# A change to a kernel

A Trainium2 kernel in Tile for eight cores. Each change is traced through the code before it is run; then its result is given, and at the end why.

## The inputs

From the reference program:

~~~python
kernel_name = 'mk_prb_d1_jaxref_r4_f7141c'
~~~

The reference program's inputs, by name, type and shape, before any split over the cores:

~~~text
L0_attn_input_tensor: bfloat16 [8, 512, 256]
L0_attn_ln_gamma: bfloat16 [256]
L0_attn_ln_beta: bfloat16 [256]
L0_attn_W_in: bfloat16 [256, 1160]
L0_attn_b_in: bfloat16 [1160]
L0_attn_A_log: bfloat16 [8]
L0_attn_D_skip: bfloat16 [8]
L0_attn_dt_bias: bfloat16 [8]
L0_attn_W_out: bfloat16 [512, 256]
L0_attn_b_out: bfloat16 [256]
L0_ffn_Wq: bfloat16 [256, 256]
L0_ffn_bq: bfloat16 [256]
L0_ffn_Wk: bfloat16 [256, 256]
L0_ffn_bk: bfloat16 [256]
L0_ffn_Wv: bfloat16 [256, 256]
L0_ffn_bv: bfloat16 [256]
L0_ffn_Wo: bfloat16 [256, 256]
L0_ffn_bo: bfloat16 [256]
L0_ffn_router_w: bfloat16 [256, 1]
L0_ffn_router_b: bfloat16 [1]
L0_ffn_W1: bfloat16 [4, 256, 1024]
L0_ffn_b1: bfloat16 [4, 1024]
L0_ffn_W2: bfloat16 [4, 1024, 256]
L0_ffn_b2: bfloat16 [4, 256]
L0_ffn_ln1_g: bfloat16 [256]
L0_ffn_ln1_b: bfloat16 [256]
L0_ffn_ln2_g: bfloat16 [256]
L0_ffn_ln2_b: bfloat16 [256]
~~~

## The kernel

This version passes the check below.

~~~python
from concourse import bass, mybir
from concourse.bass import MemoryType
BF = mybir.dt.bfloat16
F32 = mybir.dt.float32
F16 = mybir.dt.float16
I32 = mybir.dt.int32
ACT = mybir.ActivationFunctionType
OP = mybir.AluOpType
AX = mybir.AxisListType
EPS = 1e-5
def input_shard_spec():
    return {"L0_attn_input_tensor": (("core_a", "core_b", "hbm"), None, None)}
def bc(ap, dim, n):
    s = list(ap.shape)
    return ap.unsqueeze(dim).broadcast_to(s[:dim] + [n] + s[dim:])
def kernel(tc, ins, outs):
    nc = tc.nc
    V, S, T, G = nc.vector, nc.scalar, nc.tensor, nc.gpsimd
    A = {k[8:]: v for k, v in ins.items() if k.startswith("L0_attn_")}
    F = {k[7:]: v for k, v in ins.items() if k.startswith("L0_ffn_")}
    x_in = A["input_tensor"]
    import contextlib
    es = contextlib.ExitStack()
    with es:
        cst = es.enter_context(tc.tile_pool(name="cst", bufs=1))
        es_a = contextlib.ExitStack()
        pha = es_a.enter_context(tc.tile_pool(name="pha", bufs=1))
        wk = es_a.enter_context(tc.tile_pool(name="wk", bufs=2))
        def ct(shape, dt, name):
            return cst.tile(shape, dt, name=name, tag=name)
        def at(shape, dt, name):
            return pha.tile(shape, dt, name=name, tag=name)
        x_sb = ct([128, 4, 256], BF, "x_sb")
        for tb in range(4):
            nc.sync.dma_start(out=x_sb[:, tb, :], in_=x_in[0, tb * 128:(tb + 1) * 128, :])
        def load_w(name, src, eng, kd, n):
            t = (at if name in ("win", "wq", "wkk", "wv", "wout") else ct)([128, kd, n], BF, name)
            eng.dma_start(out=t[:], in_=src.rearrange("(k p) n -> p k n", p=128))
            return t
        wq = load_w("wq", F["Wq"][:, :], nc.scalar, 2, 256)
        wkk = load_w("wkk", F["Wk"][:, :], nc.scalar, 2, 256)
        vr = ct([64, 128], BF, "vr")
        def row(r, src, n):
            nc.gpsimd.dma_start(out=vr[r:r + n, :], in_=src.rearrange("(r c) -> r c", c=128))
        row(0, A["ln_gamma"][:], 2)
        row(2, A["ln_beta"][:], 2)
        row(4, A["b_in"][1024:1152], 1)
        nc.gpsimd.dma_start(out=vr[5:6, 0:64], in_=A["b_in"][1088:1152].unsqueeze(0))
        nc.gpsimd.dma_start(out=vr[5:6, 64:128], in_=A["b_in"][1024:1088].unsqueeze(0))
        row(6, F["bq"][:], 2)
        row(8, F["bk"][:], 2)
        nc.gpsimd.dma_start(out=vr[10:42, :], in_=F["b1"].rearrange("e (r c) -> (e r) c", c=128))
        def bcast(name, src, n):
            t = ct([128, n], BF, name)
            nc.sync.dma_start(out=t[:], in_=bc(src, 0, 128))
            return t
        win = load_w("win", A["W_in"][:, :], nc.sync, 2, 1160)
        wv = load_w("wv", F["Wv"][:, :], nc.scalar, 2, 256)
        bin_b = bcast("bin_b", A["b_in"][:], 1160)
        dtb_b = bcast("dtb_b", A["dt_bias"][:], 8)
        alog_b = bcast("alog_b", A["A_log"][:], 8)
        dsk_b = bcast("dsk_b", A["D_skip"][:], 8)
        bv_b = bcast("bv_b", F["bv"][:], 256)
        wo = load_w("wo", F["Wo"][:, :], nc.sync, 2, 256)
        wout = load_w("wout", A["W_out"][:, :], nc.sync, 4, 256)
        bo_b = bcast("bo_b", F["bo"][:], 256)
        bout_b = bcast("bout_b", A["b_out"][:], 256)
        g1_b = bcast("g1_b", F["ln1_g"][:], 256)
        b1l_b = bcast("b1l_b", F["ln1_b"][:], 256)
        g2_b = bcast("g2_b", F["ln2_g"][:], 256)
        b2l_b = bcast("b2l_b", F["ln2_b"][:], 256)
        rw_b = bcast("rw_b", F["router_w"].rearrange("a b -> (a b)"), 256)
        rb_b = bcast("rb_b", F["router_b"][:], 1)
        b2_b = bcast("b2_b", F["b2"].rearrange("e n -> (e n)"), 1024)
        w1 = ct([128, 4, 2, 1024], BF, "w1")
        w2 = ct([128, 4, 8, 256], BF, "w2")
        for e in range(4):
            nc.sync.dma_start(out=w1[:, e], in_=F["W1"][e].rearrange("(k p) n -> p k n", p=128))
            nc.sync.dma_start(out=w2[:, e], in_=F["W2"][e].rearrange("(k p) n -> p k n", p=128))
        one_bf = ct([128, 128], BF, "one_bf")
        V.memset(one_bf[:], 1.0)
        one_h = ct([128, 128], F16, "one_h")
        V.memset(one_h[:], 1.0)
        ident = ct([128, 128], BF, "ident")
        G.affine_select(out=ident[:], in_=one_bf[:], pattern=[[-1, 128]], compare_op=OP.is_equal, fill=0.0, base=0, channel_multiplier=1)
        tri_bf = ct([128, 128], BF, "tri_bf")
        G.affine_select(out=tri_bf[:], in_=one_bf[:], pattern=[[1, 128]], compare_op=OP.is_ge, fill=0.0, base=0, channel_multiplier=-1)
        tri_h = ct([128, 128], F16, "tri_h")
        G.affine_select(out=tri_h[:], in_=one_h[:], pattern=[[1, 128]], compare_op=OP.is_ge, fill=0.0, base=0, channel_multiplier=-1)
        u_h = ct([128, 128], F16, "u_h")
        G.affine_select(out=u_h[:], in_=one_h[:], pattern=[[-1, 128]], compare_op=OP.is_gt, fill=0.0, base=0, channel_multiplier=1)
        hm = ct([128, 8], F32, "hm")
        V.memset(hm[:], 1.0)
        G.affine_select(out=hm[:], in_=hm[:], pattern=[[-16, 8]], compare_op=OP.is_ge, fill=0.0, base=0, channel_multiplier=1)
        G.affine_select(out=hm[:], in_=hm[:], pattern=[[16, 8]], compare_op=OP.is_ge, fill=0.0, base=15, channel_multiplier=-1)
        nhalf = ct([128, 8], F32, "nhalf")
        V.memset(nhalf[:], -0.5)
        def ln_stats(src, name, n):
            st = ct([128, n, 6], F32, name + "st")
            mv = ct([128, n, 2], F32, name + "mv")
            for i in range(n):
                V.bn_stats(out=st[:, i, :], in_=src(i))
            for i in range(n):
                V.bn_aggr(out=mv[:, i, :], in_=st[:, i, :])
            return mv
        psA = es_a.enter_context(tc.tile_pool(name="psA", bufs=2, space=MemoryType.PSUM))
        psS = es_a.enter_context(tc.tile_pool(name="psS", bufs=2, space=MemoryType.PSUM))
        psO = es_a.enter_context(tc.tile_pool(name="psO", bufs=2, space=MemoryType.PSUM))
        def pA(dt=F32, n=512):
            return psA.tile([128, n], dt, name="pA", tag="pA")
        mv = ln_stats(lambda i: x_sb[:, i, :], "x", 4)
        rs = ct([128, 8], F32, "rs")
        ve = ct([128, 8], F32, "ve")
        V.tensor_scalar(out=ve[:, 0:4], in0=mv[:, :, 1], scalar1=EPS, scalar2=None, op0=OP.add)
        V.scalar_tensor_tensor(out=ve[:, 4:8], in0=ve[:, 0:4], scalar=EPS, in1=mv[:, :, 1], op0=OP.mult, op1=OP.add)
        G.tensor_tensor(out=rs[:], in0=ve[:], in1=nhalf[:], op=OP.pow)
        xn = ct([128, 4, 256], F32, "xn")
        xnb = at([128, 4, 256], BF, "xnb")
        nmb = at([128, 4, 256], BF, "nmb")
        for i in range(4):
            V.tensor_scalar(out=xnb[:, i, :], in0=x_sb[:, i, :], scalar1=mv[:, i, 0:1], scalar2=rs[:, i:i + 1], op0=OP.subtract, op1=OP.mult)
        for i in range(4):
            V.tensor_scalar(out=nmb[:, i, :], in0=x_sb[:, i, :], scalar1=mv[:, i, 0:1], scalar2=rs[:, 4 + i:5 + i], op0=OP.subtract, op1=OP.mult)
        for i in range(4):
            G.tensor_scalar(out=xn[:, i, :], in0=x_sb[:, i, :], scalar1=mv[:, i, 0:1], scalar2=rs[:, i:i + 1], op0=OP.subtract, op1=OP.mult)
        vc = ct([128, 64], F32, "vc")
        pt = pA(BF, 1024)
        T.transpose(pt[:, 0:42], vr[0:42, :], ident[0:42, 0:42])
        V.tensor_copy(out=vc[:, 0:42], in_=pt[:, 0:42])
        xT = at([128, 2, 512], BF, "xT")
        uT = at([128, 2, 512], BF, "uT")
        for kd in range(2):
            pt = pA(BF, 1024)
            for tb in range(4):
                T.transpose(pt[:, tb * 128:(tb + 1) * 128], xnb[:, tb, kd * 128:(kd + 1) * 128], ident[:])
            S.copy(out=xT[:, kd, :], in_=pt[:, 0:512])
        qT = at([128, 2, 512], BF, "qT")
        kT = at([128, 2, 512], BF, "kT")
        kz = [at([128, 512], BF, "kz%d" % h) for h in range(16)]
        vaug = at([128, 4, 16, 17], BF, "vaug")
        G.memset(vaug[:], 1.0)
        def proj_fm(dst, w, col, m):
            p = pA()
            for kd in range(2):
                T.matmul(p[:], lhsT=w[:, kd, m * 128:(m + 1) * 128], rhs=xT[:, kd, :], start=(kd == 0), stop=(kd == 1))
            return p
        for m in range(2):
            p = proj_fm(qT, wq, 6, m)
            V.tensor_scalar(out=qT[:, m, :], in0=p[:], scalar1=vc[:, 6 + m:7 + m], scalar2=0.25, op0=OP.add, op1=OP.mult)
            p = proj_fm(kT, wkk, 8, m)
            V.tensor_scalar(out=kT[:, m, :], in0=p[:], scalar1=vc[:, 8 + m:9 + m], scalar2=None, op0=OP.add)
            for h in range(m * 8, m * 8 + 8):
                V.tensor_scalar(out=kz[h][:], in0=kT[:, m, :], scalar1=hm[:, h % 8:h % 8 + 1], scalar2=None, op0=OP.mult)
        for kb in range(4):
            p = pA()
            for kd in range(2):
                T.matmul(p[:, 0:256], lhsT=xT[:, kd, kb * 128:(kb + 1) * 128], rhs=wv[:, kd, :], start=(kd == 0), stop=(kd == 1))
            V.tensor_tensor(out=vaug[:, kb, :, 0:16], in0=p[:, 0:256].rearrange("p (h d) -> p h d", d=16), in1=bv_b[:].rearrange("p (h d) -> p h d", d=16), op=OP.add)
        attn = ct([128, 4, 256], BF, "attn")
        o_sb = ct([128, 4, 16], F32, "o_rz")
        ptp = es_a.enter_context(tc.tile_pool(name="ptp", bufs=4))
        for half in range(2):
            o = [psO.tile([128, 16, 17], F32, name="o", tag="o") for _ in range(2)]
            for h in range(16):
                sc = psS.tile([128, 4, 256], F32, name="sc", tag="sc")
                for kb in range(4):
                    T.matmul(sc[:, kb, :], lhsT=kz[h][:, kb * 128:(kb + 1) * 128], rhs=qT[:, h // 8, half * 256:(half + 1) * 256], start=True, stop=True)
                pt = ptp.tile([128, 4, 256], BF, name="pt", tag="pt")
                S.activation(out=pt[:], in_=sc[:], func=ACT.Exp)
                for q in range(2):
                    for kb in range(4):
                        T.matmul(o[q][:, h, :], lhsT=pt[:, kb, q * 128:(q + 1) * 128], rhs=vaug[:, kb, h, :], start=(kb == 0), stop=(kb == 3))
            for q in range(2):
                qb = half * 2 + q
                V.reciprocal(out=o_sb[:, qb, :], in_=o[q][:, :, 16])
                V.tensor_tensor(out=attn[:, qb, :].rearrange("p (h d) -> p h d", d=16), in0=o[q][:, :, 0:16], in1=bc(o_sb[:, qb, :], 2, 16), op=OP.mult)
        for kd in range(2):
            pt = pA(BF, 1024)
            for tb in range(4):
                T.transpose(pt[:, tb * 128:(tb + 1) * 128], nmb[:, tb, kd * 128:(kd + 1) * 128], ident[:])
            V.tensor_scalar(out=uT[:, kd, :], in0=pt[:, 0:512], scalar1=vc[:, kd:kd + 1], scalar2=vc[:, 2 + kd:3 + kd], op0=OP.mult, op1=OP.add)
        wcb = at([128, 2, 128], BF, "wcb")
        G.tensor_copy(out=wcb[:, :, 0:64], in_=win[:, :, 1088:1152])
        G.tensor_copy(out=wcb[:, :, 64:128], in_=win[:, :, 1024:1088])
        btm = at([128, 4, 128], BF, "btm")
        G.memset(btm[:], 0.0)
        dtp = ct([128, 4, 8], F32, "dtp")
        dbias = ct([128, 8], F32, "dbias")
        V.tensor_tensor(out=dbias[:], in0=bin_b[:, 1152:1160], in1=dtb_b[:], op=OP.add)
        for tb in range(4):
            p = pA()
            for kd in range(2):
                T.matmul(p[:, 0:136], lhsT=uT[:, kd, tb * 128:(tb + 1) * 128], rhs=win[:, kd, 1024:1160], start=(kd == 0), stop=(kd == 1))
            V.tensor_tensor(out=dtp[:, tb, :], in0=p[:, 128:136], in1=dbias[:], op=OP.add)
            V.tensor_tensor(out=btm[:, tb, 0:64], in0=p[:, 0:64], in1=bin_b[:, 1024:1088], op=OP.add)
        dab = ct([128, 32], F32, "dab")
        dtv = ct([128, 4, 8], F32, "dtv")
        dtf = dtp[:].rearrange("p a b -> p (a b)")
        V.scalar_tensor_tensor(out=dab[:], in0=dtf, scalar=-1.0, in1=dtf, op0=OP.mult, op1=OP.min)
        S.activation(out=dab[:], in_=dab[:], func=ACT.Exp)
        S.activation(out=dab[:], in_=dab[:], func=ACT.Ln, bias=1.0)
        V.scalar_tensor_tensor(out=dtv[:].rearrange("p a b -> p (a b)"), in0=dtf, scalar=0.0, in1=dab[:], op0=OP.max, op1=OP.add)
        aneg = ct([128, 8], F32, "aneg")
        S.activation(out=aneg[:], in_=alog_b[:], func=ACT.Exp)
        dta = ct([128, 4, 8], F16, "dta")
        dtt = ct([128, 4, 8], F32, "dtt")
        V.tensor_tensor(out=dtt[:], in0=dtv[:], in1=bc(aneg[:], 1, 4), op=OP.mult)
        V.tensor_scalar(out=dta[:], in0=dtt[:], scalar1=-1.0, scalar2=-60000.0, op0=OP.mult, op1=OP.max)
        pd = pA()
        dflat = dta[:].rearrange("p a b -> p (a b)")
        T.matmul(pd[:, 0:32], lhsT=tri_h[:], rhs=dflat, start=True, stop=True)
        T.matmul(pd[:, 32:64], lhsT=u_h[:], rhs=dflat, start=True, stop=True)
        T.matmul(pd[:, 64:96], lhsT=one_h[:], rhs=dflat, start=True, stop=True)
        dec = ct([128, 3, 4, 8], F32, "dec")
        S.activation(out=dec[:].rearrange("p a b c -> p (a b c)"), in_=pd[:, 0:96], func=ACT.Exp)
        bT = at([128, 512], BF, "bT")
        cT = at([128, 512], BF, "cT")
        G.memset(bT[64:128, :], 0.0)
        p = pA()
        for kd in range(2):
            T.matmul(p[:], lhsT=win[:, kd, 1024:1152], rhs=uT[:, kd, :], start=(kd == 0), stop=(kd == 1))
        V.tensor_scalar(out=bT[0:64, :], in0=p[0:64, :], scalar1=vc[0:64, 4:5], scalar2=None, op0=OP.add)
        p = pA()
        for kd in range(2):
            T.matmul(p[:], lhsT=wcb[:, kd, :], rhs=uT[:, kd, :], start=(kd == 0), stop=(kd == 1))
        V.tensor_scalar(out=cT[:], in0=p[:], scalar1=vc[:, 5:6], scalar2=None, op0=OP.add)
        xs = at([128, 4, 512], BF, "xs")
        sz = at([128, 4, 512], BF, "sz")
        dtx = at([128, 4, 512], BF, "dtx")
        dtxe = at([128, 4, 512], BF, "dtxe")
        xd = at([128, 4, 512], BF, "xd")
        ded = ct([128, 4, 8], F32, "ded")
        V.tensor_tensor(out=ded[:], in0=dec[:, 1], in1=dtv[:], op=OP.mult)
        def hv(ap):
            return ap.rearrange("p (h d) -> p h d", d=64)
        for tb in range(4):
            p = pA()
            for kd in range(2):
                T.matmul(p[:], lhsT=uT[:, kd, tb * 128:(tb + 1) * 128], rhs=win[:, kd, 512:1024], start=(kd == 0), stop=(kd == 1))
            V.tensor_tensor(out=xs[:, tb, :], in0=p[:], in1=bin_b[:, 512:1024], op=OP.add)
            V.tensor_tensor(out=hv(dtx[:, tb, :]), in0=hv(xs[:, tb, :]), in1=bc(dtv[:, tb, :], 2, 64), op=OP.mult)
            G.tensor_tensor(out=hv(dtxe[:, tb, :]), in0=hv(xs[:, tb, :]), in1=bc(ded[:, tb, :], 2, 64), op=OP.mult)
            G.tensor_tensor(out=hv(xd[:, tb, :]), in0=hv(xs[:, tb, :]), in1=bc(dsk_b[:], 2, 64), op=OP.mult)
        for tb in range(4):
            p = pA()
            for kd in range(2):
                T.matmul(p[:], lhsT=uT[:, kd, tb * 128:(tb + 1) * 128], rhs=win[:, kd, 0:512], start=(kd == 0), stop=(kd == 1))
            zt = wk.tile([128, 512], BF, name="zt", tag="zt")
            th = wk.tile([128, 512], BF, name="th", tag="th")
            V.tensor_tensor(out=zt[:], in0=p[:], in1=bin_b[:, 0:512], op=OP.add)
            S.activation(out=th[:], in_=zt[:], func=ACT.Tanh, scale=0.5)
            V.scalar_tensor_tensor(out=sz[:, tb, :], in0=th[:], scalar=1.0, in1=zt[:], op0=OP.add, op1=OP.mult)
        yT = at([128, 4, 512], BF, "yT")
        st_bf = None
        st_f = None
        for c in range(4):
            cs = slice(c * 128, (c + 1) * 128)
            pg = pA()
            T.matmul(pg[:, 0:128], lhsT=bT[:, cs], rhs=cT[:, cs], start=True, stop=True)
            gm = wk.tile([128, 128], BF, name="gm", tag="gm")
            V.tensor_tensor(out=gm[:], in0=pg[:, 0:128], in1=tri_bf[:], op=OP.mult)
            dr = wk.tile([128, 8, 128], F16, name="dr", tag="dr")
            G.tensor_tensor(out=dr[:], in0=bc(tri_h[:], 1, 8), in1=bc(dta[:, c, :], 2, 128), op=OP.mult)
            L = wk.tile([128, 8, 128], BF, name="L", tag="L")
            for hh in range(2):
                pl = pA()
                T.matmul(pl[:], lhsT=u_h[:], rhs=dr[:, hh * 4:hh * 4 + 4, :].rearrange("p a b -> p (a b)"), start=True, stop=True)
                S.activation(out=L[:, hh * 4:hh * 4 + 4, :].rearrange("p a b -> p (a b)"), in_=pl[:], func=ACT.Exp)
            M = wk.tile([128, 8, 128], BF, name="M", tag="M")
            V.tensor_tensor(out=M[:], in0=L[:], in1=bc(gm[:], 1, 8), op=OP.mult)
            py = pA()
            for h in range(8):
                T.matmul(py[:, h * 64:(h + 1) * 64], lhsT=M[:, h, :], rhs=dtx[:, c, h * 64:(h + 1) * 64], start=True, stop=True)
            y = wk.tile([128, 512], BF, name="y", tag="y")
            V.tensor_tensor(out=y[:], in0=py[:], in1=xd[:, c, :], op=OP.add)
            if c > 0:
                pi = pA()
                T.matmul(pi[:], lhsT=cT[:, cs], rhs=st_bf[:], start=True, stop=True)
                yi = wk.tile([128, 512], BF, name="yi", tag="yi")
                V.tensor_tensor(out=hv(yi[:]), in0=hv(pi[:]), in1=bc(dec[:, 0, c, :], 2, 64), op=OP.mult)
                V.tensor_tensor(out=y[:], in0=y[:], in1=yi[:], op=OP.add)
            V.tensor_tensor(out=y[:], in0=y[:], in1=sz[:, c, :], op=OP.mult)
            pt = pA(BF, 1024)
            for j in range(4):
                T.transpose(pt[:, j * 128:(j + 1) * 128], y[:, j * 128:(j + 1) * 128], ident[:])
            V.tensor_scalar(out=yT[:, :, cs], in0=pt[:, 0:512].rearrange("p (j t) -> p j t", j=4), scalar1=0.5, scalar2=None, op0=OP.mult)
            if c < 3:
                ps = pA()
                T.matmul(ps[:], lhsT=btm[:, c, :], rhs=dtxe[:, c, :], start=True, stop=True)
                nf = wk.tile([128, 512], F32, name="st_f", tag="st_f")
                nb = wk.tile([128, 512], BF, name="st_bf", tag="st_bf")
                if st_f is None:
                    V.tensor_copy(out=nf[:], in_=ps[:])
                else:
                    tmp = wk.tile([128, 512], F32, name="sttmp", tag="sttmp")
                    G.tensor_tensor(out=hv(tmp[:]), in0=hv(st_f[:]), in1=bc(dec[:, 2, c, :], 2, 64), op=OP.mult)
                    V.tensor_tensor(out=nf[:], in0=tmp[:], in1=ps[:], op=OP.add)
                G.tensor_copy(out=nb[:], in_=nf[:])
                st_f, st_bf = nf, nb
        base = ct([128, 4, 256], F32, "base")
        xx = at([128, 4, 256], F32, "xx")
        G.tensor_tensor(out=xx[:], in0=x_sb[:], in1=xn[:], op=OP.add)
        G.tensor_tensor(out=xx[:], in0=xx[:], in1=bc(bout_b[:], 1, 4), op=OP.add)
        for tb in range(4):
            p = pA()
            for j in range(4):
                T.matmul(p[:, 0:256], lhsT=yT[:, j, tb * 128:(tb + 1) * 128], rhs=wout[:, j, :], start=(j == 0), stop=(j == 3))
            V.tensor_tensor(out=base[:, tb, :], in0=p[:, 0:256], in1=xx[:, tb, :], op=OP.add)
        es_a.close()
        phb = es.enter_context(tc.tile_pool(name="phb", bufs=1))
        def bt(shape, dt, name):
            return phb.tile(shape, dt, name=name, tag=name)
        psB = es.enter_context(tc.tile_pool(name="psB", bufs=4, space=MemoryType.PSUM))
        def pB(dt=F32, n=512):
            return psB.tile([128, n], dt, name="pB", tag="pB")
        aT = bt([128, 2, 512], BF, "aT")
        xo = bt([128, 4, 256], F32, "xo")
        G.tensor_tensor(out=xo[:], in0=xn[:], in1=bc(bo_b[:], 1, 4), op=OP.add)
        r1 = bt([128, 4, 256], F32, "r1")
        for tb in range(4):
            pt = pB(BF, 1024)
            for kd in range(2):
                T.transpose(pt[:, kd * 128:(kd + 1) * 128], attn[:, tb, kd * 128:(kd + 1) * 128], ident[:])
            V.tensor_copy(out=aT[:, :, tb * 128:(tb + 1) * 128], in_=pt[:, 0:256].rearrange("p (k t) -> p k t", k=2))
            p = pB()
            for kd in range(2):
                T.matmul(p[:, 0:256], lhsT=aT[:, kd, tb * 128:(tb + 1) * 128], rhs=wo[:, kd, :], start=(kd == 0), stop=(kd == 1))
            V.tensor_tensor(out=r1[:, tb, :], in0=p[:, 0:256], in1=xo[:, tb, :], op=OP.add)
        def layernorm(src, gam, bet, dst, name):
            m = ln_stats(lambda i: src[:, i, :], name, 4)
            v2 = ct([128, 4], F32, name + "ve")
            r = ct([128, 4], F32, name + "rs")
            V.tensor_scalar(out=v2[:], in0=m[:, :, 1], scalar1=EPS, scalar2=None, op0=OP.add)
            G.tensor_tensor(out=r[:], in0=v2[:], in1=nhalf[:, 0:4], op=OP.pow)
            for i in range(4):
                V.tensor_scalar(out=dst[:, i, :], in0=src[:, i, :], scalar1=m[:, i, 0:1], scalar2=r[:, i:i + 1], op0=OP.subtract, op1=OP.mult)
                V.tensor_tensor(out=dst[:, i, :], in0=dst[:, i, :], in1=gam[:], op=OP.mult)
                V.tensor_tensor(out=dst[:, i, :], in0=dst[:, i, :], in1=bet[:], op=OP.add)
        x1 = bt([128, 4, 256], F32, "x1")
        layernorm(r1, g1_b, b1l_b, x1, "l1")
        x1b = bt([128, 4, 256], BF, "x1b")
        V.tensor_copy(out=x1b[:], in_=x1[:])
        x1T = bt([128, 2, 512], BF, "x1T")
        for tb in range(4):
            pt = pB(BF, 1024)
            for kd in range(2):
                T.transpose(pt[:, kd * 128:(kd + 1) * 128], x1b[:, tb, kd * 128:(kd + 1) * 128], ident[:])
            V.tensor_copy(out=x1T[:, :, tb * 128:(tb + 1) * 128], in_=pt[:, 0:256].rearrange("p (k t) -> p k t", k=2))
        keys = ct([128, 4], F32, "keys")
        kj = bt([128, 4, 256], F32, "kj")
        V.tensor_tensor(out=kj[:], in0=x1[:], in1=bc(rw_b[:], 1, 4), op=OP.mult)
        V.tensor_reduce(out=keys[:], in_=kj[:], axis=AX.X, op=OP.add)
        V.tensor_scalar(out=keys[:], in0=keys[:], scalar1=rb_b[:, 0:1], scalar2=None, op0=OP.add)
        ki = ct([128, 4], I32, "ki")
        kf = ct([128, 4], F32, "kf")
        gt = ct([128, 4], F32, "gt")
        V.tensor_copy(out=ki[:], in_=keys[:])
        V.tensor_copy(out=kf[:], in_=ki[:])
        V.tensor_tensor(out=gt[:], in0=kf[:], in1=keys[:], op=OP.is_gt)
        V.tensor_tensor(out=kf[:], in0=kf[:], in1=gt[:], op=OP.subtract)
        V.tensor_copy(out=ki[:], in_=kf[:])
        V.tensor_scalar(out=ki[:], in0=ki[:], scalar1=3, scalar2=None, op0=OP.bitwise_and)
        V.tensor_copy(out=kf[:], in_=ki[:])
        msk = ct([128, 4, 4], F32, "msk")
        for e in range(4):
            V.tensor_scalar(out=msk[:, e, :], in0=kf[:], scalar1=float(e), scalar2=None, op0=OP.is_equal)
        acc = bt([128, 4, 256], F32, "acc")
        hp = es.enter_context(tc.tile_pool(name="hp", bufs=2))
        for e in range(4):
            hT = hp.tile([128, 8, 512], BF, name="hT", tag="hT")
            for f in range(8):
                p = pB()
                for kd in range(2):
                    T.matmul(p[:], lhsT=w1[:, e, kd, f * 128:(f + 1) * 128], rhs=x1T[:, kd, :], start=(kd == 0), stop=(kd == 1))
                col = vc[:, 10 + e * 8 + f:11 + e * 8 + f]
                if f % 2:
                    S.activation(out=hT[:, f, :], in_=p[:], func=ACT.Relu, bias=col)
                else:
                    V.tensor_scalar(out=hT[:, f, :], in0=p[:], scalar1=col, scalar2=0.0, op0=OP.add, op1=OP.max)
            for tb in range(4):
                p = pB()
                for f in range(8):
                    T.matmul(p[:, 0:256], lhsT=hT[:, f, tb * 128:(tb + 1) * 128], rhs=w2[:, e, f, :], start=(f == 0), stop=(f == 7))
                src = x1 if e == 0 else acc
                V.scalar_tensor_tensor(out=acc[:, tb, :], in0=p[:, 0:256], scalar=msk[:, e, tb:tb + 1], in1=src[:, tb, :], op0=OP.mult, op1=OP.add)
                V.scalar_tensor_tensor(out=acc[:, tb, :], in0=b2_b[:, e * 256:(e + 1) * 256], scalar=msk[:, e, tb:tb + 1], in1=acc[:, tb, :], op0=OP.mult, op1=OP.add)
        y2 = bt([128, 4, 256], F32, "y2")
        layernorm(acc, g2_b, b2l_b, y2, "l2")
        mine = ct([128, 4, 256], BF, "mine")
        V.tensor_tensor(out=mine[:], in0=y2[:], in1=base[:], op=OP.add)
        every = ct([128, 8, 4, 256], BF, "every")
        ev = every[:].rearrange("p r t d -> p r (t d)")
        with tc.collective(replica_groups=[list(range(8))], shared_outs=[ev], sems=1) as cc:
            (recv,) = cc.sems
            inc = cc.remote_dma_broadcast_einops(ev, mine[:].rearrange("p t d -> p (t d)"), remote_sem=recv, repeat="R p f -> S p R f")
            cc.wait_inc(recv, inc, acquire=[ev])
        for r in range(8):
            nc.sync.dma_start(out=outs[0][r].rearrange("(t p) d -> p t d", p=128), in_=every[:, r])
~~~

## The check

Each version is built for the chip and then run in the instruction-level simulator with its race detector on. The run must end, and the outputs must be finite and agree with the reference within bounds. A version can fail by a data race, a semaphore race, a deadlock, NaN or inf, wrong values, a read of memory that it has not written, or a refusal by the build. The simulator fills memory that was never written with NaN and refuses most reads of bytes that still belong to an earlier tile. Tile gives a tile its slot at its first write; tiles of one tag take their slots in the order in which the code first writes them, while other ready work may be reordered; a deadlock over slots is found when the kernel is built.

## Change 1, to the kernel above

~~~diff
--- before.py
+++ after.py
@@ -31,34 +31,36 @@
         def at(shape, dt, name):
             return pha.tile(shape, dt, name=name, tag=name)
         x_sb = ct([128, 4, 256], BF, "x_sb")
-        for tb in range(4):
-            nc.sync.dma_start(out=x_sb[:, tb, :], in_=x_in[0, tb * 128:(tb + 1) * 128, :])
         def load_w(name, src, eng, kd, n):
             t = (at if name in ("win", "wq", "wkk", "wv", "wout") else ct)([128, kd, n], BF, name)
             eng.dma_start(out=t[:], in_=src.rearrange("(k p) n -> p k n", p=128))
             return t
+        for tb in range(4):
+            (nc.sync if tb % 2 == 0 else nc.scalar).dma_start(out=x_sb[:, tb, :], in_=x_in[0, tb * 128:(tb + 1) * 128, :])
         wq = load_w("wq", F["Wq"][:, :], nc.scalar, 2, 256)
         wkk = load_w("wkk", F["Wk"][:, :], nc.scalar, 2, 256)
         vr = ct([64, 128], BF, "vr")
         def row(r, src, n):
-            nc.gpsimd.dma_start(out=vr[r:r + n, :], in_=src.rearrange("(r c) -> r c", c=128))
+            nc.sync.dma_start(out=vr[r:r + n, :], in_=src.rearrange("(r c) -> r c", c=128))
         row(0, A["ln_gamma"][:], 2)
         row(2, A["ln_beta"][:], 2)
-        row(4, A["b_in"][1024:1152], 1)
-        nc.gpsimd.dma_start(out=vr[5:6, 0:64], in_=A["b_in"][1088:1152].unsqueeze(0))
-        nc.gpsimd.dma_start(out=vr[5:6, 64:128], in_=A["b_in"][1024:1088].unsqueeze(0))
         row(6, F["bq"][:], 2)
         row(8, F["bk"][:], 2)
-        nc.gpsimd.dma_start(out=vr[10:42, :], in_=F["b1"].rearrange("e (r c) -> (e r) c", c=128))
+        row(4, A["b_in"][1024:1152], 1)
+        nc.sync.dma_start(out=vr[5:6, 0:64], in_=A["b_in"][1088:1152].unsqueeze(0))
+        nc.sync.dma_start(out=vr[5:6, 64:128], in_=A["b_in"][1024:1088].unsqueeze(0))
+        nc.sync.dma_start(out=vr[10:42, :], in_=F["b1"].rearrange("e (r c) -> (e r) c", c=128))
         def bcast(name, src, n):
             t = ct([128, n], BF, name)
             nc.sync.dma_start(out=t[:], in_=bc(src, 0, 128))
             return t
-        win = load_w("win", A["W_in"][:, :], nc.sync, 2, 1160)
+        win = at([128, 2, 1160], BF, "win")
+        nc.scalar.dma_start(out=win[:, :, 1024:1160], in_=A["W_in"][:, 1024:1160].rearrange("(k p) n -> p k n", p=128))
         wv = load_w("wv", F["Wv"][:, :], nc.scalar, 2, 256)
-        bin_b = bcast("bin_b", A["b_in"][:], 1160)
+        nc.scalar.dma_start(out=win[:, :, 0:1024], in_=A["W_in"][:, 0:1024].rearrange("(k p) n -> p k n", p=128))
         dtb_b = bcast("dtb_b", A["dt_bias"][:], 8)
         alog_b = bcast("alog_b", A["A_log"][:], 8)
+        bin_b = bcast("bin_b", A["b_in"][:], 1160)
         dsk_b = bcast("dsk_b", A["D_skip"][:], 8)
         bv_b = bcast("bv_b", F["bv"][:], 256)
         wo = load_w("wo", F["Wo"][:, :], nc.sync, 2, 256)
@@ -93,6 +95,9 @@
         V.memset(hm[:], 1.0)
         G.affine_select(out=hm[:], in_=hm[:], pattern=[[-16, 8]], compare_op=OP.is_ge, fill=0.0, base=0, channel_multiplier=1)
         G.affine_select(out=hm[:], in_=hm[:], pattern=[[16, 8]], compare_op=OP.is_ge, fill=0.0, base=15, channel_multiplier=-1)
+        sqj = ct([128, 8], F32, "sqj")
+        V.memset(sqj[:], 1.0)
+        S.activation(out=sqj[:], in_=sqj[:], func=ACT.Sqrt)
         nhalf = ct([128, 8], F32, "nhalf")
         V.memset(nhalf[:], -0.5)
         def ln_stats(src, name, n):
@@ -113,7 +118,8 @@
         ve = ct([128, 8], F32, "ve")
         V.tensor_scalar(out=ve[:, 0:4], in0=mv[:, :, 1], scalar1=EPS, scalar2=None, op0=OP.add)
         V.scalar_tensor_tensor(out=ve[:, 4:8], in0=ve[:, 0:4], scalar=EPS, in1=mv[:, :, 1], op0=OP.mult, op1=OP.add)
-        G.tensor_tensor(out=rs[:], in0=ve[:], in1=nhalf[:], op=OP.pow)
+        S.activation(out=ve[:], in_=ve[:], func=ACT.Sqrt)
+        V.reciprocal(out=rs[:], in_=ve[:])
         xn = ct([128, 4, 256], F32, "xn")
         xnb = at([128, 4, 256], BF, "xnb")
         nmb = at([128, 4, 256], BF, "nmb")
@@ -121,8 +127,6 @@
             V.tensor_scalar(out=xnb[:, i, :], in0=x_sb[:, i, :], scalar1=mv[:, i, 0:1], scalar2=rs[:, i:i + 1], op0=OP.subtract, op1=OP.mult)
         for i in range(4):
             V.tensor_scalar(out=nmb[:, i, :], in0=x_sb[:, i, :], scalar1=mv[:, i, 0:1], scalar2=rs[:, 4 + i:5 + i], op0=OP.subtract, op1=OP.mult)
-        for i in range(4):
-            G.tensor_scalar(out=xn[:, i, :], in0=x_sb[:, i, :], scalar1=mv[:, i, 0:1], scalar2=rs[:, i:i + 1], op0=OP.subtract, op1=OP.mult)
         vc = ct([128, 64], F32, "vc")
         pt = pA(BF, 1024)
         T.transpose(pt[:, 0:42], vr[0:42, :], ident[0:42, 0:42])
@@ -134,54 +138,11 @@
             for tb in range(4):
                 T.transpose(pt[:, tb * 128:(tb + 1) * 128], xnb[:, tb, kd * 128:(kd + 1) * 128], ident[:])
             S.copy(out=xT[:, kd, :], in_=pt[:, 0:512])
-        qT = at([128, 2, 512], BF, "qT")
-        kT = at([128, 2, 512], BF, "kT")
-        kz = [at([128, 512], BF, "kz%d" % h) for h in range(16)]
-        vaug = at([128, 4, 16, 17], BF, "vaug")
-        G.memset(vaug[:], 1.0)
-        def proj_fm(dst, w, col, m):
-            p = pA()
-            for kd in range(2):
-                T.matmul(p[:], lhsT=w[:, kd, m * 128:(m + 1) * 128], rhs=xT[:, kd, :], start=(kd == 0), stop=(kd == 1))
-            return p
-        for m in range(2):
-            p = proj_fm(qT, wq, 6, m)
-            V.tensor_scalar(out=qT[:, m, :], in0=p[:], scalar1=vc[:, 6 + m:7 + m], scalar2=0.25, op0=OP.add, op1=OP.mult)
-            p = proj_fm(kT, wkk, 8, m)
-            V.tensor_scalar(out=kT[:, m, :], in0=p[:], scalar1=vc[:, 8 + m:9 + m], scalar2=None, op0=OP.add)
-            for h in range(m * 8, m * 8 + 8):
-                V.tensor_scalar(out=kz[h][:], in0=kT[:, m, :], scalar1=hm[:, h % 8:h % 8 + 1], scalar2=None, op0=OP.mult)
-        for kb in range(4):
-            p = pA()
-            for kd in range(2):
-                T.matmul(p[:, 0:256], lhsT=xT[:, kd, kb * 128:(kb + 1) * 128], rhs=wv[:, kd, :], start=(kd == 0), stop=(kd == 1))
-            V.tensor_tensor(out=vaug[:, kb, :, 0:16], in0=p[:, 0:256].rearrange("p (h d) -> p h d", d=16), in1=bv_b[:].rearrange("p (h d) -> p h d", d=16), op=OP.add)
-        attn = ct([128, 4, 256], BF, "attn")
-        o_sb = ct([128, 4, 16], F32, "o_rz")
-        ptp = es_a.enter_context(tc.tile_pool(name="ptp", bufs=4))
-        for half in range(2):
-            o = [psO.tile([128, 16, 17], F32, name="o", tag="o") for _ in range(2)]
-            for h in range(16):
-                sc = psS.tile([128, 4, 256], F32, name="sc", tag="sc")
-                for kb in range(4):
-                    T.matmul(sc[:, kb, :], lhsT=kz[h][:, kb * 128:(kb + 1) * 128], rhs=qT[:, h // 8, half * 256:(half + 1) * 256], start=True, stop=True)
-                pt = ptp.tile([128, 4, 256], BF, name="pt", tag="pt")
-                S.activation(out=pt[:], in_=sc[:], func=ACT.Exp)
-                for q in range(2):
-                    for kb in range(4):
-                        T.matmul(o[q][:, h, :], lhsT=pt[:, kb, q * 128:(q + 1) * 128], rhs=vaug[:, kb, h, :], start=(kb == 0), stop=(kb == 3))
-            for q in range(2):
-                qb = half * 2 + q
-                V.reciprocal(out=o_sb[:, qb, :], in_=o[q][:, :, 16])
-                V.tensor_tensor(out=attn[:, qb, :].rearrange("p (h d) -> p h d", d=16), in0=o[q][:, :, 0:16], in1=bc(o_sb[:, qb, :], 2, 16), op=OP.mult)
         for kd in range(2):
             pt = pA(BF, 1024)
             for tb in range(4):
                 T.transpose(pt[:, tb * 128:(tb + 1) * 128], nmb[:, tb, kd * 128:(kd + 1) * 128], ident[:])
             V.tensor_scalar(out=uT[:, kd, :], in0=pt[:, 0:512], scalar1=vc[:, kd:kd + 1], scalar2=vc[:, 2 + kd:3 + kd], op0=OP.mult, op1=OP.add)
-        wcb = at([128, 2, 128], BF, "wcb")
-        G.tensor_copy(out=wcb[:, :, 0:64], in_=win[:, :, 1088:1152])
-        G.tensor_copy(out=wcb[:, :, 64:128], in_=win[:, :, 1024:1088])
         btm = at([128, 4, 128], BF, "btm")
         G.memset(btm[:], 0.0)
         dtp = ct([128, 4, 8], F32, "dtp")
@@ -193,6 +154,8 @@
                 T.matmul(p[:, 0:136], lhsT=uT[:, kd, tb * 128:(tb + 1) * 128], rhs=win[:, kd, 1024:1160], start=(kd == 0), stop=(kd == 1))
             V.tensor_tensor(out=dtp[:, tb, :], in0=p[:, 128:136], in1=dbias[:], op=OP.add)
             V.tensor_tensor(out=btm[:, tb, 0:64], in0=p[:, 0:64], in1=bin_b[:, 1024:1088], op=OP.add)
+        aneg = ct([128, 8], F32, "aneg")
+        S.activation(out=aneg[:], in_=alog_b[:], func=ACT.Exp)
         dab = ct([128, 32], F32, "dab")
         dtv = ct([128, 4, 8], F32, "dtv")
         dtf = dtp[:].rearrange("p a b -> p (a b)")
@@ -200,8 +163,6 @@
         S.activation(out=dab[:], in_=dab[:], func=ACT.Exp)
         S.activation(out=dab[:], in_=dab[:], func=ACT.Ln, bias=1.0)
         V.scalar_tensor_tensor(out=dtv[:].rearrange("p a b -> p (a b)"), in0=dtf, scalar=0.0, in1=dab[:], op0=OP.max, op1=OP.add)
-        aneg = ct([128, 8], F32, "aneg")
-        S.activation(out=aneg[:], in_=alog_b[:], func=ACT.Exp)
         dta = ct([128, 4, 8], F16, "dta")
         dtt = ct([128, 4, 8], F32, "dtt")
         V.tensor_tensor(out=dtt[:], in0=dtv[:], in1=bc(aneg[:], 1, 4), op=OP.mult)
@@ -213,27 +174,62 @@
         T.matmul(pd[:, 64:96], lhsT=one_h[:], rhs=dflat, start=True, stop=True)
         dec = ct([128, 3, 4, 8], F32, "dec")
         S.activation(out=dec[:].rearrange("p a b c -> p (a b c)"), in_=pd[:, 0:96], func=ACT.Exp)
+        qT = at([128, 2, 512], BF, "qT")
+        kT = at([128, 2, 512], BF, "kT")
+        kz = [at([128, 512], BF, "kz%d" % h) for h in range(16)]
+        vaug = at([128, 4, 16, 17], BF, "vaug")
+        G.memset(vaug[:], 1.0)
+        def proj_fm(w, m):
+            p = pA()
+            for kd in range(2):
+                T.matmul(p[:], lhsT=w[:, kd, m * 128:(m + 1) * 128], rhs=xT[:, kd, :], start=(kd == 0), stop=(kd == 1))
+            return p
+        def do_kz(h):
+            V.tensor_scalar(out=kz[h][:], in0=kT[:, h // 8, :], scalar1=hm[:, h % 8:h % 8 + 1], scalar2=None, op0=OP.mult)
+        def do_q(m):
+            p = proj_fm(wq, m)
+            V.tensor_scalar(out=qT[:, m, :], in0=p[:], scalar1=vc[:, 6 + m:7 + m], scalar2=0.25, op0=OP.add, op1=OP.mult)
+        def do_k(m):
+            p = proj_fm(wkk, m)
+            V.tensor_scalar(out=kT[:, m, :], in0=p[:], scalar1=vc[:, 8 + m:9 + m], scalar2=None, op0=OP.add)
+        def do_v(kb):
+            p = pA()
+            for kd in range(2):
+                T.matmul(p[:, 0:256], lhsT=xT[:, kd, kb * 128:(kb + 1) * 128], rhs=wv[:, kd, :], start=(kd == 0), stop=(kd == 1))
+            V.tensor_tensor(out=vaug[:, kb, :, 0:16], in0=p[:, 0:256].rearrange("p (h d) -> p h d", d=16), in1=bv_b[:].rearrange("p (h d) -> p h d", d=16), op=OP.add)
+        do_q(0)
+        do_k(0)
+        for h in range(3):
+            do_kz(h)
+        fill = []
+        for h in range(3, 8):
+            fill.append(lambda h=h: do_kz(h))
+        wcb = at([128, 2, 128], BF, "wcb")
+        G.tensor_copy(out=wcb[:, :, 0:64], in_=win[:, :, 1088:1152])
+        G.tensor_copy(out=wcb[:, :, 64:128], in_=win[:, :, 1024:1088])
         bT = at([128, 512], BF, "bT")
         cT = at([128, 512], BF, "cT")
         G.memset(bT[64:128, :], 0.0)
-        p = pA()
-        for kd in range(2):
-            T.matmul(p[:], lhsT=win[:, kd, 1024:1152], rhs=uT[:, kd, :], start=(kd == 0), stop=(kd == 1))
-        V.tensor_scalar(out=bT[0:64, :], in0=p[0:64, :], scalar1=vc[0:64, 4:5], scalar2=None, op0=OP.add)
-        p = pA()
-        for kd in range(2):
-            T.matmul(p[:], lhsT=wcb[:, kd, :], rhs=uT[:, kd, :], start=(kd == 0), stop=(kd == 1))
-        V.tensor_scalar(out=cT[:], in0=p[:], scalar1=vc[:, 5:6], scalar2=None, op0=OP.add)
+        def do_bc():
+            p = pA()
+            for kd in range(2):
+                T.matmul(p[:], lhsT=win[:, kd, 1024:1152], rhs=uT[:, kd, :], start=(kd == 0), stop=(kd == 1))
+            V.tensor_scalar(out=bT[0:64, :], in0=p[0:64, :], scalar1=vc[0:64, 4:5], scalar2=None, op0=OP.add)
+            p = pA()
+            for kd in range(2):
+                T.matmul(p[:], lhsT=wcb[:, kd, :], rhs=uT[:, kd, :], start=(kd == 0), stop=(kd == 1))
+            V.tensor_scalar(out=cT[:], in0=p[:], scalar1=vc[:, 5:6], scalar2=None, op0=OP.add)
         xs = at([128, 4, 512], BF, "xs")
         sz = at([128, 4, 512], BF, "sz")
         dtx = at([128, 4, 512], BF, "dtx")
         dtxe = at([128, 4, 512], BF, "dtxe")
         xd = at([128, 4, 512], BF, "xd")
         ded = ct([128, 4, 8], F32, "ded")
-        V.tensor_tensor(out=ded[:], in0=dec[:, 1], in1=dtv[:], op=OP.mult)
         def hv(ap):
             return ap.rearrange("p (h d) -> p h d", d=64)
-        for tb in range(4):
+        def do_xs(tb):
+            if tb == 0:
+                V.tensor_tensor(out=ded[:], in0=dec[:, 1], in1=dtv[:], op=OP.mult)
             p = pA()
             for kd in range(2):
                 T.matmul(p[:], lhsT=uT[:, kd, tb * 128:(tb + 1) * 128], rhs=win[:, kd, 512:1024], start=(kd == 0), stop=(kd == 1))
@@ -241,7 +237,7 @@
             V.tensor_tensor(out=hv(dtx[:, tb, :]), in0=hv(xs[:, tb, :]), in1=bc(dtv[:, tb, :], 2, 64), op=OP.mult)
             G.tensor_tensor(out=hv(dtxe[:, tb, :]), in0=hv(xs[:, tb, :]), in1=bc(ded[:, tb, :], 2, 64), op=OP.mult)
             G.tensor_tensor(out=hv(xd[:, tb, :]), in0=hv(xs[:, tb, :]), in1=bc(dsk_b[:], 2, 64), op=OP.mult)
-        for tb in range(4):
+        def do_z(tb):
             p = pA()
             for kd in range(2):
                 T.matmul(p[:], lhsT=uT[:, kd, tb * 128:(tb + 1) * 128], rhs=win[:, kd, 0:512], start=(kd == 0), stop=(kd == 1))
@@ -251,61 +247,140 @@
             S.activation(out=th[:], in_=zt[:], func=ACT.Tanh, scale=0.5)
             V.scalar_tensor_tensor(out=sz[:, tb, :], in0=th[:], scalar=1.0, in1=zt[:], op0=OP.add, op1=OP.mult)
         yT = at([128, 4, 512], BF, "yT")
-        st_bf = None
-        st_f = None
-        for c in range(4):
+        ss = {"bf": None, "f": None}
+        drs = {}
+        def do_dr(c):
+            drs[c] = wk.tile([128, 8, 128], F16, name="dr", tag="dr")
+            G.tensor_tensor(out=drs[c][:], in0=bc(tri_h[:], 1, 8), in1=bc(dta[:, c, :], 2, 128), op=OP.mult)
+        gms = {}
+        Ls = {}
+        Ms = {}
+        ys = {}
+        def do_gm(c):
             cs = slice(c * 128, (c + 1) * 128)
             pg = pA()
             T.matmul(pg[:, 0:128], lhsT=bT[:, cs], rhs=cT[:, cs], start=True, stop=True)
-            gm = wk.tile([128, 128], BF, name="gm", tag="gm")
-            V.tensor_tensor(out=gm[:], in0=pg[:, 0:128], in1=tri_bf[:], op=OP.mult)
-            dr = wk.tile([128, 8, 128], F16, name="dr", tag="dr")
-            G.tensor_tensor(out=dr[:], in0=bc(tri_h[:], 1, 8), in1=bc(dta[:, c, :], 2, 128), op=OP.mult)
-            L = wk.tile([128, 8, 128], BF, name="L", tag="L")
-            for hh in range(2):
-                pl = pA()
-                T.matmul(pl[:], lhsT=u_h[:], rhs=dr[:, hh * 4:hh * 4 + 4, :].rearrange("p a b -> p (a b)"), start=True, stop=True)
-                S.activation(out=L[:, hh * 4:hh * 4 + 4, :].rearrange("p a b -> p (a b)"), in_=pl[:], func=ACT.Exp)
-            M = wk.tile([128, 8, 128], BF, name="M", tag="M")
-            V.tensor_tensor(out=M[:], in0=L[:], in1=bc(gm[:], 1, 8), op=OP.mult)
+            gms[c] = wk.tile([128, 128], BF, name="gm", tag="gm")
+            V.tensor_tensor(out=gms[c][:], in0=pg[:, 0:128], in1=tri_bf[:], op=OP.mult)
+        def do_L(c, hh):
+            if hh == 0:
+                Ls[c] = wk.tile([128, 8, 128], BF, name="L", tag="L")
+                Ms[c] = wk.tile([128, 8, 128], BF, name="M", tag="M")
+            L, M = Ls[c], Ms[c]
+            pl = pA()
+            T.matmul(pl[:], lhsT=u_h[:], rhs=drs[c][:, hh * 4:hh * 4 + 4, :].rearrange("p a b -> p (a b)"), start=True, stop=True)
+            S.activation(out=L[:, hh * 4:hh * 4 + 4, :].rearrange("p a b -> p (a b)"), in_=pl[:], func=ACT.Exp)
+            V.tensor_tensor(out=M[:, hh * 4:hh * 4 + 4, :], in0=L[:, hh * 4:hh * 4 + 4, :], in1=bc(gms[c][:], 1, 4), op=OP.mult)
+        def do_y(c):
             py = pA()
             for h in range(8):
-                T.matmul(py[:, h * 64:(h + 1) * 64], lhsT=M[:, h, :], rhs=dtx[:, c, h * 64:(h + 1) * 64], start=True, stop=True)
-            y = wk.tile([128, 512], BF, name="y", tag="y")
-            V.tensor_tensor(out=y[:], in0=py[:], in1=xd[:, c, :], op=OP.add)
+                T.matmul(py[:, h * 64:(h + 1) * 64], lhsT=Ms[c][:, h, :], rhs=dtx[:, c, h * 64:(h + 1) * 64], start=True, stop=True)
+            ys[c] = wk.tile([128, 512], BF, name="y", tag="y")
+            V.tensor_tensor(out=ys[c][:], in0=py[:], in1=xd[:, c, :], op=OP.add)
+        def do_inter(c):
+            y = ys[c]
             if c > 0:
                 pi = pA()
-                T.matmul(pi[:], lhsT=cT[:, cs], rhs=st_bf[:], start=True, stop=True)
+                T.matmul(pi[:], lhsT=cT[:, c * 128:(c + 1) * 128], rhs=ss["bf"][:], start=True, stop=True)
                 yi = wk.tile([128, 512], BF, name="yi", tag="yi")
                 V.tensor_tensor(out=hv(yi[:]), in0=hv(pi[:]), in1=bc(dec[:, 0, c, :], 2, 64), op=OP.mult)
                 V.tensor_tensor(out=y[:], in0=y[:], in1=yi[:], op=OP.add)
             V.tensor_tensor(out=y[:], in0=y[:], in1=sz[:, c, :], op=OP.mult)
+        def do_yT(c):
             pt = pA(BF, 1024)
             for j in range(4):
-                T.transpose(pt[:, j * 128:(j + 1) * 128], y[:, j * 128:(j + 1) * 128], ident[:])
-            V.tensor_scalar(out=yT[:, :, cs], in0=pt[:, 0:512].rearrange("p (j t) -> p j t", j=4), scalar1=0.5, scalar2=None, op0=OP.mult)
-            if c < 3:
-                ps = pA()
-                T.matmul(ps[:], lhsT=btm[:, c, :], rhs=dtxe[:, c, :], start=True, stop=True)
-                nf = wk.tile([128, 512], F32, name="st_f", tag="st_f")
-                nb = wk.tile([128, 512], BF, name="st_bf", tag="st_bf")
-                if st_f is None:
-                    V.tensor_copy(out=nf[:], in_=ps[:])
-                else:
-                    tmp = wk.tile([128, 512], F32, name="sttmp", tag="sttmp")
-                    G.tensor_tensor(out=hv(tmp[:]), in0=hv(st_f[:]), in1=bc(dec[:, 2, c, :], 2, 64), op=OP.mult)
-                    V.tensor_tensor(out=nf[:], in0=tmp[:], in1=ps[:], op=OP.add)
-                G.tensor_copy(out=nb[:], in_=nf[:])
-                st_f, st_bf = nf, nb
+                T.transpose(pt[:, j * 128:(j + 1) * 128], ys[c][:, j * 128:(j + 1) * 128], ident[:])
+            V.tensor_scalar(out=yT[:, :, c * 128:(c + 1) * 128], in0=pt[:, 0:512].rearrange("p (j t) -> p j t", j=4), scalar1=0.5, scalar2=None, op0=OP.mult)
+        def do_state(c):
+            ps = pA()
+            T.matmul(ps[:], lhsT=btm[:, c, :], rhs=dtxe[:, c, :], start=True, stop=True)
+            nf = wk.tile([128, 512], F32, name="st_f", tag="st_f")
+            nb = wk.tile([128, 512], BF, name="st_bf", tag="st_bf")
+            if ss["f"] is None:
+                V.tensor_copy(out=nf[:], in_=ps[:])
+            else:
+                tmp = wk.tile([128, 512], F32, name="sttmp", tag="sttmp")
+                G.tensor_tensor(out=hv(tmp[:]), in0=hv(ss["f"][:]), in1=bc(dec[:, 2, c, :], 2, 64), op=OP.mult)
+                V.tensor_tensor(out=nf[:], in0=tmp[:], in1=ps[:], op=OP.add)
+            G.tensor_copy(out=nb[:], in_=nf[:])
+            ss["f"], ss["bf"] = nf, nb
         base = ct([128, 4, 256], F32, "base")
         xx = at([128, 4, 256], F32, "xx")
-        G.tensor_tensor(out=xx[:], in0=x_sb[:], in1=xn[:], op=OP.add)
-        G.tensor_tensor(out=xx[:], in0=xx[:], in1=bc(bout_b[:], 1, 4), op=OP.add)
-        for tb in range(4):
+        def do_xn(i):
+            G.tensor_scalar(out=xn[:, i, :], in0=x_sb[:, i, :], scalar1=mv[:, i, 0:1], scalar2=rs[:, i:i + 1], op0=OP.subtract, op1=OP.mult)
+        def do_xx(i):
+            G.tensor_tensor(out=xx[:, i, :], in0=x_sb[:, i, :], in1=xn[:, i, :], op=OP.add)
+            G.tensor_tensor(out=xx[:, i, :], in0=xx[:, i, :], in1=bout_b[:], op=OP.add)
+        def do_base(tb):
             p = pA()
             for j in range(4):
                 T.matmul(p[:, 0:256], lhsT=yT[:, j, tb * 128:(tb + 1) * 128], rhs=wout[:, j, :], start=(j == 0), stop=(j == 3))
             V.tensor_tensor(out=base[:, tb, :], in0=p[:, 0:256], in1=xx[:, tb, :], op=OP.add)
+        f = fill.append
+        f(lambda: (do_q(1), do_dr(0)))
+        f(lambda: (do_k(1), do_kz(8)))
+        f(lambda: (do_bc(), do_kz(9)))
+        for c in range(4):
+            f(lambda c=c: (do_xs(c), do_kz(10 + c)))
+            if c == 0:
+                f(lambda: (do_gm(0), do_kz(14), do_kz(15)))
+            f(lambda c=c: (do_z(c), do_xn(c)))
+            if c > 0:
+                f(lambda c=c: do_gm(c))
+            f(lambda c=c: do_L(c, 0))
+            f(lambda c=c: (do_L(c, 1), do_dr(c + 1) if c < 3 else None))
+            f(lambda c=c: do_y(c))
+            f(lambda c=c: do_inter(c))
+            f(lambda c=c: (do_yT(c), do_xx(c)))
+            if c < 3:
+                f(lambda c=c: do_state(c))
+            f(lambda c=c: do_base(c))
+        attn = ct([128, 4, 256], BF, "attn")
+        o_sb = ct([128, 4, 16], F32, "o_rz")
+        ptp = es_a.enter_context(tc.tile_pool(name="ptp", bufs=4))
+        nfill = len(fill)
+        done = 0
+        prev = None
+        def do_pv(half, h, o, pt):
+            for q in range(2):
+                for kb in range(4):
+                    T.matmul(o[q][:, h, :], lhsT=pt[:, kb, q * 128:(q + 1) * 128], rhs=vaug[:, kb, h, :], start=(kb == 0), stop=(kb == 3))
+            if h == 15:
+                for q in range(2):
+                    qb = half * 2 + q
+                    V.reciprocal(out=o_sb[:, qb, :], in_=o[q][:, :, 16])
+                    V.tensor_tensor(out=attn[:, qb, :].rearrange("p (h d) -> p h d", d=16), in0=o[q][:, :, 0:16], in1=bc(o_sb[:, qb, :], 2, 16), op=OP.mult)
+        for half in range(2):
+            o = [psO.tile([128, 16, 17], F32, name="o", tag="o") for _ in range(2)]
+            for h in range(16):
+                sc = psS.tile([128, 4, 256], F32, name="sc", tag="sc")
+                for kb in range(4):
+                    T.matmul(sc[:, kb, :], lhsT=kz[h][:, kb * 128:(kb + 1) * 128], rhs=qT[:, h // 8, half * 256:(half + 1) * 256], start=True, stop=True)
+                pt = ptp.tile([128, 4, 256], BF, name="pt", tag="pt")
+                S.activation(out=pt[:], in_=sc[:], func=ACT.Exp)
+                ci = half * 16 + h
+                if ci < 4:
+                    do_v(ci)
+                if prev is not None and ci >= 4:
+                    if isinstance(prev, list):
+                        for a in prev:
+                            do_pv(*a)
+                        prev = None
+                if ci < 4:
+                    prev = (prev or []) + [(half, h, o, pt)]
+                else:
+                    if prev is not None:
+                        for a in prev:
+                            do_pv(*a)
+                    prev = None
+                    do_pv(half, h, o, pt)
+                want = min(nfill, ((ci + 1) * nfill + 29) // 30)
+                while done < want:
+                    fill[done]()
+                    done += 1
+        while done < nfill:
+            fill[done]()
+            done += 1
         es_a.close()
         phb = es.enter_context(tc.tile_pool(name="phb", bufs=1))
         def bt(shape, dt, name):
~~~

### Trace

1. The hunks, in order:
   - x_sb loads alternate between the sync and scalar queues.
   - vr row loads move from gpsimd to sync and are reordered.
   - win is loaded in two column pieces on scalar; bin_b is loaded later.
   - sqj [128,8] F32 is added, with a memset and an in-place Sqrt.
   - rs comes from ACT Sqrt on ve plus a V reciprocal, instead of the G pow.
   - The xn block and the whole attention block leave their place; uT, the dt block and dec come before them; aneg moves earlier.
   - Projections, B/C, xs, z and the scan become functions (do_q, do_k, do_kz, do_v, do_bc, do_xs, do_z, do_dr, do_gm, do_L, do_y, do_inter, do_yT, do_state, do_base, do_xn, do_xx). Most of their calls are queued in `fill`, with tiles kept in dicts under the wk tags.
   - The head loop emits scores, exp and PV, then a quota of `fill` entries per step. PV for ci 0 to 3 is delayed through `prev`.

2. Loads. Are all bytes of vr[0:42] written before the transpose? Rows 0-1, 2-3, 6-7, 8-9, row 4, row 5 in halves 0:64 and 64:128, and rows 10:42: all present, and `T.transpose(pt[:, 0:42], vr[0:42, :], ...)` comes after. win columns 1024:1160 and 0:1024 together cover 1160. bin_b is issued before `dbias` reads it.

3. rs. ve[:, 0:8] is filled by the two V instructions, then `S.activation(out=ve[:], in_=ve[:], func=ACT.Sqrt)` and `V.reciprocal(out=rs[:], in_=ve[:])`. Reciprocal of sqrt equals the power -0.5. The Trainium skill recommends a Sqrt and VectorE reciprocal pair in place of Rsqrt, in the page "ScalarE: Activation LUTs". For the second half, ve = EPS·(var+EPS)+var is positive unless var is negative, so no NaN arises here. nhalf is still written for `layernorm`.

4. dt block before attention. It reads uT, win, bin_b, dtb_b, alog_b, tri_h, u_h and one_h, all written earlier. aneg only moves above dab. This holds.

5. `fill`, numbered by hand. Before the list, do_q(0), do_k(0) and kz[0..2] are done.
   - 0-4: kz[3]..kz[7].
   - 5: q(1), dr(0). 6: k(1), kz[8]. 7: bc, kz[9].
   - c=0: 8 xs0 with kz[10]; 9 gm0 with kz[14], kz[15]; 10 z0; 11 L(0,0); 12 L(0,1) and dr(1); 13 y0; 14 inter0; 15 yT0; 16 state0; 17 base0.
   - c=1: 18 xs1 with kz[11]; 19 z1; 20 gm1; 21, 22 L; 23 y1; 24 inter1; 25 yT1; 26 state1; 27 base1.
   - c=2: 28 xs2 with kz[12], through 37.
   - c=3: 38 xs3 with kz[13], through 46, since state is skipped.
   nfill = 5 + 3 + 10 + 10 + 10 + 9 = 47.

6. Does each kz[h] get written before head h reads it as `lhsT=kz[h][:, kb * 128:(kb + 1) * 128]`? After trip ci the number done is `((ci + 1) * nfill + 29) // 30`:
   - ci=0: 76//30 = 2, so kz[3], kz[4].
   - ci=1: 123//30 = 4, so kz[5], kz[6].
   - ci=2: 170//30 = 5, so kz[7].
   - ci=3: 217//30 = 7, so q(1), k(1), kz[8].
   - ci=4: 264//30 = 8, so kz[9].
   - ci=5: 311//30 = 10, so kz[10], kz[14], kz[15].
   - ci=6: 11. ci=7: 405//30 = 13. ci=8: 452//30 = 15. ci=9: 499//30 = 16.
   - ci=10: 546//30 = 18, so entries 0 to 17.
   Heads 3 to 10 find their kz written. qT[:, 1] is written at entry 5 and kT[:, 1] at entry 6, both after ci=3, before head 8.

7. Trip ci=11. The scores matmul for h=11 is emitted at the top of the trip, with done = 18. kz[11] is written only by `do_kz(10 + c)` with c=1, entry 18, and entry 18 runs at the end of this trip: 593//30 = 19. So four matmuls read kz[11] before any instruction has written it. Could another name cover those bytes? `kz = [at([128, 512], BF, "kz%d" % h) ...]` gives each its own tag, with no memset. Nothing else writes kz[11].

8. Could reordering rescue it? The later do_kz(11) stands after the read in program order, so it is tracked as a write after a read and is ordered behind the matmul. Nothing makes the matmul wait for it.

9. The next heads. h=12 needs entry 28, but done is 19 at the top of ci=12. h=13 needs entry 38; after ci=12, (13·47+29)//30 = 640//30 = 21. Both are also read unwritten. Heads 14 and 15 are written at entry 9. So three heads of the first half read unwritten kz tiles; in the second half kz[12] arrives by 28/47 of the list (ci=18: 922//30 = 30), before head 12 of that half.

10. Delayed PV. ptp has 4 slots; pt of ci=4 is the fifth `pt`, and its exp stands before the delayed PV that frees pt 0. Is that a cycle? The delayed PV matmuls read pt 0 to 3 and vaug and write o, none of which depends on pt 4, and they stand on the tensor queue ahead of the PV of ci=4. The exp waits on ScalarE only; do_v for 0 to 3 is already emitted with `G.memset(vaug[:], 1.0)` before it. No cycle.

11. Remaining places. PSUM is 2 + 4 + 2 = 8 banks, unchanged. The second half's o waits for the first half's reads at h == 15, emitted earlier. State order: state0 at 16 precedes inter1 at 24, state1 at 26 precedes inter2, so `ss["bf"]` is the state before chunk c. gm, dr, L and M rotate over two slots with each read emitted before the third write. xn[:, i] is written with z(i) before do_xx(i), and all four before `xo`.

12. Weighing. The one fault found is certain on every schedule: the score matmuls of head 11 in the first half name kz[11] with no earlier write, followed by kz[12] and kz[13]. Had the read gone through, the fill value would be NaN; but the read itself comes first. Because the tile has no slot until its first write, the builder could also stumble over it, as a refusal or a stall; the printed lines do not decide that wording. The forecast is a read of memory never written.

Verdict before the run: it reads memory that it has not written, or goes out of bounds (chance of passing: 3 in 100).

### Result

The version read memory that it had not written, or went out of bounds.

~~~text
concourse.bass_interp.WorkerFailure: Worker process crashed during simulation: 1 (exit code 1), 2 (exit code 1), 3 (exit code 1), 4 (exit code 1), 5 (exit code 1), 6 (exit code 1), 7 (exit code 1), 8 (exit code 1)
Worker 1 raised RuntimeError: Attempt to read data for sbuf tensor kz11_311 (id: 71) accessed memory that's uninitialized
(The other workers' errors are in this exception's `raised`, and on stderr.)
~~~

## Trying a fix

Step 7 found it: the message's "kz11" is kz[11], written too late by `do_kz(10 + c)`; step 9 adds kz[12] and kz[13]. A repair must write all three before their first-half heads. Entry 9 suits: it follows kT[:, 1] and leaves the entry count unchanged.

~~~diff
--- before.py
+++ after.py
@@ -322,7 +322,7 @@
         f(lambda: (do_bc(), do_kz(9)))
         for c in range(4):
-            f(lambda c=c: (do_xs(c), do_kz(10 + c)))
+            f(lambda c=c: do_xs(c))
             if c == 0:
-                f(lambda: (do_gm(0), do_kz(14), do_kz(15)))
+                f(lambda: (do_gm(0), [do_kz(h) for h in range(10, 16)]))
             f(lambda c=c: (do_z(c), do_xn(c)))
             if c > 0:
~~~

Entry 9 runs at the end of trip ci=5, so kz[10] to kz[15] are written before head 10. kT[:, 1] comes at entry 6 and the list keeps 47 entries, so heads 3 to 9 keep their order. No tile or slot is added. The remaining risk is a fault hidden so far, such as the exp of the fifth pt before the delayed PV, or the Sqrt values; both look sound. Chance of passing: 88 in 100.

The patched version passed the check.

The run confirms that the patched version passes; it was not run on a chip. The patch cures the fault: `kz[10]` to `kz[15]` are now all emitted at the end of ci=5. It adds no wait beyond what those writes need. It gives up spreading the writes of `kz[10]` to `kz[13]` over entries 8, 18, 28 and 38, so six VectorE multiplies now stand together. `kz[12]` and `kz[13]` were not tested apart from `kz[11]`.

## Why change 1 failed

The deciding rule is Tile's: it takes dependencies from the accesses in the order written, so a write emitted later becomes a write after the read, never its source. What protected these lines before the change was plain program order: the original kernel wrote all sixteen `kz` tiles before its head loop.

A chip would be harmed too: the scores would use whatever bytes lay there.

The trace in hindsight. The forecast before the first run was right, and step 7 decided it. Recounted, the 47 entries and every quota in steps 6, 7 and 9 hold.

Step 9 has one slip: "arrives by 28/47 of the list". Entry 28 is the twenty-ninth entry, reached at the end of ci=17, since 875//30 = 29; ci=18 merely lies beyond it. The conclusion that the second half finds it written stands.

Step 12 left open whether the builder would refuse or stall on a tile read before its first write. The result settles this: the program was built, and the simulated read failed. The patched version passed, which agrees with step 10's finding that the delayed PV makes no cycle.

To carry over. When writes move into a work list drained by a quota inside the loop that reads them, compute for each trip how many entries have run at its top, and compare that with the index of the entry that writes the trip's operand.
